# A change to a kernel

A Trainium2 kernel in Tile for eight cores. Each change is traced through the code before it is run; then its result is given, and at the end why.

## The reference

~~~python
import numpy as np
import jax
import jax.numpy as jnp
def _softmax(x, axis=-1):
    return jax.nn.softmax(x, axis=axis)
def _gelu(x):
    return jax.nn.gelu(x, approximate=True)
def _silu(x):
    return jax.nn.silu(x)
def _sigmoid(x):
    return jax.nn.sigmoid(x)
def _layernorm(x, axis=-1, eps=1e-5):
    m = jnp.mean(x, axis=axis, keepdims=True)
    v = jnp.var(x, axis=axis, keepdims=True)
    return (x - m) / jnp.sqrt(v + eps)
def _scatter_add(tgt, idx, src, axis=0):
    return tgt.at[idx].add(src)
def _segment_sum(src, seg, n):
    return jax.ops.segment_sum(src, seg, n)
kernel_name = 'mk_conv_attn_hybrid_d2_conv_nchw128_cc7736'
def setup_float32(seed: int = 0):
    np.random.seed(seed)
    _w = jnp.asarray
    def _rec_inputs():
        import jax
        import jax.numpy as jnp
        _gk = jax.random.key(0)
        x = -0.0002928 + 1 * jax.random.normal(jax.random.fold_in(_gk, 1), (32, 128, 32, 32), jnp.float32)
        return x
    x = _rec_inputs()
    def _L0_conv_setup():
        import jax, jax.numpy as jnp
        import numpy as np
        PAD = 1
        key = jax.random.key(0)
        k1, k2, k3 = jax.random.split(key, 3)
        N, C, F, H, W, HH, WW = (32, 128, 128, 32, 32, 3, 3)
        x = jax.random.normal(k1, (N, C, H, W), dtype=jnp.float32)
        weight = jax.random.normal(k2, (F, C, HH, WW), dtype=jnp.float32) * 0.05
        bias = jax.random.normal(k3, (F,), dtype=jnp.float32) * 0.05
        return {'x': x, 'weight': weight, 'bias': bias}
    _L0_conv_all = _L0_conv_setup()
    _L0_conv_in = {k: v for k, v in _L0_conv_all.items() if k in ('weight', 'bias', )}
    del _L0_conv_all
    def _L1_attn_setup():
        import jax, jax.numpy as jnp
        import numpy as np
        SCALE = 0.1
        TEMP = 0.5
        EPS = 1e-06
        key = jax.random.key(0)
        k1, = jax.random.split(key, 1)
        x = jax.random.normal(k1, (4, 4096, 128), dtype=jnp.float32)
        ln_weight = jnp.ones((128,), dtype=jnp.float32)
        ln_bias = jnp.zeros((128,), dtype=jnp.float32)
        return {'x': x, 'ln_weight': ln_weight, 'ln_bias': ln_bias}
    _L1_attn_all = _L1_attn_setup()
    _L1_attn_in = {k: v for k, v in _L1_attn_all.items() if k in ('ln_weight', 'ln_bias', )}
    del _L1_attn_all
    def _L1_ffn_setup():
        import jax, jax.numpy as jnp
        import numpy as np
        B, N, D, C, E, K = (8, 8192, 128, 128, 8, 2)
        key = jax.random.key(0)
        k0, k1, k2 = jax.random.split(key, 3)
        x = jax.random.normal(k0, (B, N, D), dtype=jnp.float32)
        router_w = jax.random.normal(k1, (D, E), dtype=jnp.float32) * 0.05
        router_b = jnp.zeros((E,), dtype=jnp.float32)
        expert_w = jax.random.normal(k2, (E, D, C), dtype=jnp.float32) * (1.0 / np.sqrt(D))
        expert_b = jnp.zeros((E, C), dtype=jnp.float32)
        return {'x': x, 'router_w': router_w, 'router_b': router_b, 'expert_w': expert_w, 'expert_b': expert_b}
    _L1_ffn_all = _L1_ffn_setup()
    _L1_ffn_in = {k: v for k, v in _L1_ffn_all.items() if k in ('router_w', 'router_b', 'expert_w', 'expert_b', )}
    del _L1_ffn_all
    return {
        "x": x,
        "L0_conv_weight": _L0_conv_in["weight"],
        "L0_conv_bias": _L0_conv_in["bias"],
        "L1_attn_ln_weight": _L1_attn_in["ln_weight"],
        "L1_attn_ln_bias": _L1_attn_in["ln_bias"],
        "L1_ffn_router_w": _L1_ffn_in["router_w"],
        "L1_ffn_router_b": _L1_ffn_in["router_b"],
        "L1_ffn_expert_w": _L1_ffn_in["expert_w"],
        "L1_ffn_expert_b": _L1_ffn_in["expert_b"],
    }
def reference_float32(x, L0_conv_weight, L0_conv_bias, L1_attn_ln_weight, L1_attn_ln_bias, L1_ffn_router_w, L1_ffn_router_b, L1_ffn_expert_w, L1_ffn_expert_b):
    import jax
    import jax.numpy as jnp
    def _L0_conv_ref(x, weight, bias):
        import jax, jax.numpy as jnp
        import numpy as np
        PAD = 1
        N, C, H, W = x.shape
        F, _, HH, WW = weight.shape
        pad = PAD
        out_H = H - HH + 1 + 2 * pad
        out_W = W - WW + 1 + 2 * pad
        HHH = max(out_H, HH)
        WWW = max(out_W, WW)
        init_H = H + 2 * pad + HHH - 1
        init_W = W + 2 * pad + WWW - 1
        xp = jnp.pad(x, ((0, 0), (0, 0), (pad, init_H - pad - H), (pad, init_W - pad - W)))
        wp = jnp.pad(weight, ((0, 0), (0, 0), (0, init_H - HH), (0, init_W - WW)))
        xf = jnp.fft.rfft2(xp)
        wf = jnp.fft.rfft2(wp)
        of = jnp.einsum('nchw,fchw->nfhw', xf, jnp.conj(wf))
        out = jnp.fft.irfft2(of, s=(init_H, init_W))[..., :out_H, :out_W]
        return out + bias[None, :, None, None]
    def _L1_attn_ref(x, ln_weight, ln_bias):
        import jax, jax.numpy as jnp
        import numpy as np
        SCALE = 0.1
        TEMP = 0.5
        EPS = 1e-06
        xn = x / jnp.maximum(jnp.linalg.norm(x, axis=-1, keepdims=True), 1e-12)
        sim = jnp.einsum('bnd,bmd->bnm', xn, xn) / TEMP
        sim = jax.nn.softmax(sim, axis=-1)
        sim = sim + jax.nn.softmax(sim, axis=-2)
        x_neg = jnp.einsum('bnm,bmd->bnd', sim, x)
        y = x - SCALE * x_neg
        mu = jnp.mean(y, axis=-1, keepdims=True)
        var = jnp.mean((y - mu) ** 2, axis=-1, keepdims=True)
        out = (y - mu) / jnp.sqrt(var + EPS) * ln_weight + ln_bias
        return out
    def _L1_ffn_ref(x, router_w, router_b, expert_w, expert_b):
        import jax, jax.numpy as jnp
        import numpy as np
        B, N, D, C, E, K = (8, 8192, 128, 128, 8, 2)
        router_probs = jax.nn.softmax(x @ router_w + router_b, axis=-1)
        top_p, top_i = jax.lax.top_k(router_probs, K)
        top_p = top_p / jnp.sum(top_p, axis=-1, keepdims=True)
        expert_out = jnp.einsum('bnd,edc->bnec', x, expert_w) + expert_b
        gathered = jnp.take_along_axis(expert_out, top_i[..., None], axis=2)
        return jnp.einsum('bnk,bnkc->bnc', top_p, gathered)
    def _gn(v, G=32, eps=1e-5):
        B_, C_, H_, W_ = v.shape
        g = v.reshape(B_, G, C_ // G, H_, W_)
        m = jnp.mean(g, axis=(2, 3, 4), keepdims=True)
        s = jnp.var(g, axis=(2, 3, 4), keepdims=True)
        return ((g - m) / jnp.sqrt(s + eps)).reshape(v.shape)
    def _ln_c(v, eps=1e-6):
        m = jnp.mean(v, axis=1, keepdims=True)
        s = jnp.var(v, axis=1, keepdims=True)
        return (v - m) / jnp.sqrt(s + eps)
    def _ln_t(v, eps=1e-5):
        m = jnp.mean(v, axis=-1, keepdims=True)
        s = jnp.var(v, axis=-1, keepdims=True)
        return (v - m) / jnp.sqrt(s + eps)
    def _to_tokens(v):
        B_, C_, H_, W_ = v.shape
        return v.reshape(B_, C_, H_ * W_).transpose(0, 2, 1)
    def _from_tokens(t, like):
        B_, C_, H_, W_ = like.shape
        return t.transpose(0, 2, 1).reshape(B_, C_, H_, W_)
    x = x + _L0_conv_ref(_gn(x), L0_conv_weight, L0_conv_bias)
    t = _to_tokens(x)
    t = t + _L1_attn_ref(_ln_t(t), L1_attn_ln_weight, L1_attn_ln_bias)
    t = t + _L1_ffn_ref(_ln_t(t), L1_ffn_router_w, L1_ffn_router_b, L1_ffn_expert_w, L1_ffn_expert_b)
    x = _from_tokens(t, x)
    return x
_drawn_inputs = setup_float32
def setup_float32(seed=0):
    import zlib
    import numpy as np
    out = dict(_drawn_inputs(seed))
    spreads = {'L1_attn_ln_weight': (1.0, 0.2),
     'L1_attn_ln_bias': (0.0, 0.1),
     'L1_ffn_router_b': (0.0, 0.1),
     'L1_ffn_expert_b': (0.0, 0.342)}
    factors = {}
    for name, (base, spread) in spreads.items():
        noise = np.random.default_rng([zlib.crc32(name.encode()), seed]).standard_normal(out[name].shape)
        drawn = base * np.exp(spread * noise) if base else spread * noise
        out[name] = jnp.asarray(drawn.astype(out[name].dtype))
    for name, factor in factors.items():
        out[name] = (out[name] * factor).astype(out[name].dtype)
    return out
def setup_inputs():
    return {k: jnp.asarray(v).astype(jnp.bfloat16) for k, v in setup_float32(0).items()}
def reference(**inputs):
    out = reference_float32(**{k: v.astype(jnp.float32) for k, v in inputs.items()})
    return jax.tree.map(lambda v: v.astype(jnp.bfloat16), out)
~~~

## The kernel

This version passes the check below.

~~~python
import math
from contextlib import nullcontext
from concourse import bass, mybir
from concourse.libnrt import CoreAddress, get_dma_mask_from_physical
from concourse.masks import make_identity
from concourse.replica_groups import logical_to_physical_core_id
ACTF = mybir.ActivationFunctionType
ALU = mybir.AluOpType
AX = mybir.AxisListType
F32 = mybir.dt.float32
BF16 = mybir.dt.bfloat16
LN2 = math.log(2.0)
PSB = {"S": 2, "pa": 3, "m": 1}
def input_shard_spec():
    return {"x": (("core_a", "core_b", "hbm"), None, None, None)}
def kernel(tc, ins, outs):
    nc = tc.nc
    PE, ACT, DVE, POOL, SP = nc.tensor, nc.scalar, nc.vector, nc.gpsimd, nc.sync
    NI = 4
    out = outs[0]
    out_v = out[:, :, :, :].rearrange("(r i) c h w -> i c r (h w)", i=NI)
    def bc(ap, shape):
        return ap.broadcast_to(shape)
    with (
        tc.sbuf_pool(name="const", bufs=1) as cp,
        tc.sbuf_pool(name="big", bufs=2) as bp,
        tc.sbuf_pool(name="mid", bufs=2) as mp,
        tc.sbuf_pool(name="small", bufs=3) as sp,
        tc.tile_pool(name="dram", bufs=4, space=bass.MemoryType.DRAM) as dp,
        tc.psum_pool(name="ps", bufs=1) as pp,
    ):
        ACT.preload_act_table_set("natural_log_exp_and_others")
        xr = cp.tile([128, NI, 1024], BF16, name="xr")
        def load_x(i):
            SP.dma_start(out=xr[:, i, :], in_=ins["x"][i].rearrange("c h w -> c (h w)"))
        load_x(0)
        wf = cp.tile([128, 128, 9], BF16, name="wf")
        ACT.dma_start(out=wf[:], in_=ins["L0_conv_weight"][:, :, :, :].rearrange("f c i j -> f c (i j)"))
        ident = cp.tile([128, 128], BF16, name="ident")
        make_identity(nc, ident[:])
        grp = cp.tile([128, 128], F32, name="grp")
        POOL.memset(grp[:], 0.25)
        g3 = grp[:].rearrange("p (a b) -> p a b", b=4)
        POOL.affine_select(out=g3, in_=g3, compare_op=ALU.is_ge, fill=0.0, base=0, pattern=[[-4, 32], [0, 4]], channel_multiplier=1)
        POOL.affine_select(out=g3, in_=g3, compare_op=ALU.is_ge, fill=0.0, base=3, pattern=[[4, 32], [0, 4]], channel_multiplier=-1)
        cbias = {}
        for v in (1e-5, 18 * LN2, 1e-6):
            t = cp.tile([128, 1], F32, name="c%d" % len(cbias))
            POOL.memset(t[:], float(v))
            cbias[v] = t
        xps = []
        for k in range(2):
            t = cp.tile([128, 3, 34, 32], BF16, name="xp%d" % k)
            DVE.memset(t[:, :, 0, :], 0.0)
            DVE.memset(t[:, :, 33, :], 0.0)
            DVE.memset(t[:, 0, :, 0:1], 0.0)
            DVE.memset(t[:, 2, :, 31:32], 0.0)
            xps.append(t)
        rows = {}
        for nm, key, n in (("cb", "L0_conv_bias", 128), ("lw", "L1_attn_ln_weight", 128), ("lb", "L1_attn_ln_bias", 128), ("rb", "L1_ffn_router_b", 8)):
            t = cp.tile([128, n], BF16, name=nm)
            ACT.dma_start(out=t[:], in_=ins[key][:].unsqueeze(0).broadcast_to([128, n]))
            rows[nm] = t
        for i in range(1, NI):
            load_x(i)
        we = cp.tile([128, 8, 128], BF16, name="we")
        ACT.dma_start(out=we[:], in_=ins["L1_ffn_expert_w"][:, :, :].rearrange("e d c -> d e c"))
        rw = cp.tile([128, 8], BF16, name="rw")
        ACT.dma_start(out=rw[:], in_=ins["L1_ffn_router_w"][:, :])
        evs = [cp.tile([128, 7, 512], BF16, name="ev%d" % k) for k in range(4)]
        gcount = [0]
        st = [dict(parts=[]) for _ in range(NI)]
        def group_norm(imgs, on_act):
            n, nm = len(imgs), imgs[0]
            mv = sp.tile([128, n, 2], F32, name="mv%d" % nm, bufs=1)
            for k, i in enumerate(imgs):
                if on_act:
                    junk = mp.tile([128, 1024], BF16, name="junk", tag="xn", bufs=1)
                    ACT.activation(junk[:], xr[:, i, :], ACTF.Identity, scale=1.0 / 1024, accum_out=mv[:, k, 0:1])
                    ACT.activation(junk[:], xr[:, i, :], ACTF.Square, scale=1.0 / 32, accum_out=mv[:, k, 1:2])
                else:
                    gs = sp.tile([128, 2, 6], F32, name="gs%d" % nm, bufs=1)
                    for h in range(2):
                        DVE.bn_stats(out=gs[:, h, :], in_=xr[:, i, 512 * h : 512 * h + 512])
                    DVE.bn_aggr(out=mv[:, k, :], in_=gs[:].rearrange("p a b -> p (a b)"))
                    DVE.scalar_tensor_tensor(out=mv[:, k, 1:2], in0=mv[:, k, 0:1], scalar=mv[:, k, 0:1], in1=mv[:, k, 1:2], op0=ALU.mult, op1=ALU.add)
            yield
            pg = pp.tile([128, n, 2], F32, name="pg", tag="m", bufs=1)
            PE.matmul(pg[:].rearrange("p a b -> p (a b)"), grp[:], mv[:].rearrange("p a b -> p (a b)"))
            gm = sp.tile([128, n, 2], F32, name="gm%d" % nm, bufs=1)
            DVE.tensor_copy(out=gm[:], in_=pg[:])
            gv = sp.tile([128, n], F32, name="gv%d" % nm, bufs=1)
            DVE.tensor_tensor(out=gv[:], in0=gm[:, :, 0], in1=gm[:, :, 0], op=ALU.mult)
            DVE.tensor_tensor(out=gv[:], in0=gm[:, :, 1], in1=gv[:], op=ALU.subtract)
            gl = sp.tile([128, n], F32, name="gl%d" % nm, bufs=1)
            ACT.activation(gl[:], gv[:], ACTF.Ln, bias=cbias[1e-5][:])
            gr = sp.tile([128, n], F32, name="gr%d" % nm, bufs=1)
            ACT.activation(gr[:], gl[:], ACTF.Exp, scale=-0.5)
            gb = sp.tile([128, n], F32, name="gb%d" % nm, bufs=1)
            DVE.scalar_tensor_tensor(out=gb[:], in0=gm[:, :, 0], scalar=-1.0, in1=gr[:], op0=ALU.mult, op1=ALU.mult)
            for k, i in enumerate(imgs):
                st[i].update(gsc=gr[:, k : k + 1], gbi=gb[:, k : k + 1])
        def ln_stats(src, n, pre):
            bs = sp.tile([128, n, 6], F32, name=pre + "bs")
            mv = sp.tile([128, n, 2], F32, name=pre + "mv")
            for b in range(n):
                DVE.bn_stats(out=bs[:, b, :], in_=src[:, b, :])
                DVE.bn_aggr(out=mv[:, b, :], in_=bs[:, b, :])
            return mv
        def rstd_of(mv, n, eps, pre):
            lv = sp.tile([128, n], F32, name=pre + "lv")
            ACT.activation(lv[:], mv[:, :, 1], ACTF.Ln, bias=cbias[eps][:])
            r = sp.tile([128, n], F32, name=pre + "r")
            ACT.activation(r[:], lv[:], ACTF.Exp, scale=-0.5)
            return r
        def a_conv(i):
            d = st[i]
            xp = xps[i % 2]
            x3 = xr[:, i, :].rearrange("p (h w) -> p h w", w=32)
            for eng, j, o0, i0, n in ((DVE, 1, 0, 0, 32), (POOL, 0, 1, 0, 31), (DVE, 2, 0, 1, 31)):
                d["xl" + eng.engine.name] = eng.tensor_scalar(out=xp[:, j, 1:33, o0 : o0 + n], in0=x3[:, :, i0 : i0 + n], scalar1=d["gsc"], scalar2=d["gbi"], op0=ALU.mult, op1=ALU.add)
            t = mp.tile([128, 8, 128], F32, name="t", bufs=3)
            bs = sp.tile([128, 8, 6], F32, name="abs")
            mv = sp.tile([128, 8, 2], F32, name="amv")
            d.update(t=t, mv=mv)
            for h in range(0, 8, 2):
                pc = pp.tile([128, 2, 128], F32, name="pc", tag="pa", bufs=3)
                for k in range(2):
                    b = h + k
                    PE.matmul(pc[:, k, :], xr[:, i, 128 * b : 128 * b + 128], ident[:], start=True, stop=False)
                    for tap in (1, 4, 7, 2, 5, 8, 0, 3, 6):
                        ti, tj = divmod(tap, 3)
                        PE.matmul(pc[:, k, :], xp[:, tj, 4 * b + ti : 4 * b + ti + 4, :].rearrange("p a b -> p (a b)"), w["wt"][:, tap, :], start=False, stop=(tap == 6))
                    if k == 0:
                        yield
                DVE.tensor_tensor(out=t[:, h : h + 2, :], in0=pc[:], in1=bc(rows["cb"][:].unsqueeze(1), [128, 2, 128]), op=ALU.add)
                for b in range(h, h + 2):
                    DVE.bn_stats(out=bs[:, b, :], in_=t[:, b, :])
                    DVE.bn_aggr(out=mv[:, b, :], in_=bs[:, b, :])
                yield
        def a_chain(i):
            d = st[i]
            t, mv = d["t"], d["mv"]
            lv = sp.tile([128, 2, 8], F32, name="alv")
            DVE.tensor_scalar(out=lv[:, 0, :], in0=mv[:, :, 1], scalar1=1e-5, scalar2=None, op0=ALU.add)
            DVE.scalar_tensor_tensor(out=lv[:, 1, :], in0=lv[:, 0, :], scalar=1e-24 / 128, in1=mv[:, :, 1], op0=ALU.mult, op1=ALU.max)
            lq = sp.tile([128, 2, 8], F32, name="alq")
            ACT.activation(lq[:], lv[:], ACTF.Ln, scale=2.0**36)
            rs = sp.tile([128, 2, 8], F32, name="ars")
            ACT.activation(rs[:], lq[:], ACTF.Exp, scale=-0.5, bias=cbias[18 * LN2][:])
            rstd, xs = rs[:, 0, :], rs[:, 1, :]
            nmu = sp.tile([128, 8], F32, name="nmu")
            DVE.tensor_scalar(out=nmu[:], in0=mv[:, :, 0], scalar1=-1.0, scalar2=None, op0=ALU.mult)
            xb = sp.tile([128, 8], F32, name="xb")
            DVE.tensor_tensor(out=xb[:], in0=nmu[:], in1=xs, op=ALU.mult)
            xn = mp.tile([128, 8, 128], BF16, name="xn", bufs=1)
            z = mp.tile([128, 8, 128], BF16, name="z")
            zab = mp.tile([128, 8, 2, 128], BF16, name="zab")
            for b in range(5, 8):
                ACT.activation(xn[:, b, :], t[:, b, :], ACTF.Identity, scale=xs[:, b : b + 1], bias=xb[:, b : b + 1])
            for b in range(5):
                DVE.tensor_scalar(out=xn[:, b, :], in0=t[:, b, :], scalar1=mv[:, b, 0:1], scalar2=xs[:, b : b + 1], op0=ALU.subtract, op1=ALU.mult)
            nM = sp.tile([128, 8], F32, name="nM")
            DVE.tensor_tensor(out=nM[:], in0=xs, in1=xs, op=ALU.mult)
            DVE.scalar_tensor_tensor(out=nM[:], in0=nM[:], scalar=-2.0, in1=mv[:, :, 1], op0=ALU.mult, op1=ALU.mult)
            eM = sp.tile([128, 2, 8], F32, name="eM")
            ACT.activation(eM[:, 0, :], nM[:], ACTF.Exp, scale=-1.0)
            ACT.activation(eM[:, 1, :], nM[:], ACTF.Exp, scale=1.0)
            rA = sp.tile([128, 8], F32, name="rA")
            DVE.tensor_tensor(out=rA[:], in0=rstd, in1=eM[:, 0, :], op=ALU.mult)
            for b in range(8):
                POOL.tensor_scalar(out=z[:, b, :], in0=t[:, b, :], scalar1=nmu[:, b : b + 1], scalar2=rstd[:, b : b + 1], op0=ALU.add, op1=ALU.mult)
            for b in range(8):
                if i == 0:
                    DVE.tensor_scalar(out=zab[:, b, 0, :], in0=z[:, b, :], scalar1=eM[:, 0, b : b + 1], scalar2=None, op0=ALU.mult)
                    continue
                POOL.tensor_scalar(out=zab[:, b, 0, :], in0=t[:, b, :], scalar1=nmu[:, b : b + 1], scalar2=rA[:, b : b + 1], op0=ALU.add, op1=ALU.mult)
            POOL.tensor_tensor(out=t[:], in0=t[:], in1=bc(rows["lb"][:].unsqueeze(1), [128, 8, 128]), op=ALU.add)
            yield
            pt = pp.tile([128, 8, 128], BF16, name="pt", tag="S", bufs=2)
            for b in range(8):
                PE.transpose(pt[:, b, :], xn[:, b, :], ident[:])
            xnT = mp.tile([128, 1024], BF16, name="xnT")
            ACT.copy(xnT[:], pt[:].rearrange("p a b -> p (a b)"))
            d.update(xnT=xnT, nM=nM, eM=eM, z=z, zab=zab, tb=t)
        def stage_b(i):
            d = st[i]
            E = bp.tile([128, 8, 1024], BF16, name="E")
            rsum = sp.tile([128, 8], F32, name="rsum")
            ri = sp.tile([128, 8], F32, name="ri")
            xnT = d["xnT"]
            for m in range(8):
                ps = pp.tile([128, 1024], F32, name="ps", tag="S", bufs=2)
                for h in range(2):
                    PE.matmul(ps[:, 512 * h : 512 * h + 512], xnT[:, 128 * m : 128 * m + 128], xnT[:, 512 * h : 512 * h + 512])
                ACT.activation(E[:, m, :], ps[:], ACTF.Exp, scale=2.0 / 128, bias=d["nM"][:, m : m + 1], accum_out=rsum[:, m : m + 1])
                if m % 2 == 1:
                    DVE.reciprocal(out=ri[:, m - 1 : m + 1], in_=rsum[:, m - 1 : m + 1])
                    for b in (m - 1, m):
                        DVE.tensor_scalar(out=d["zab"][:, b, 1, :], in0=d["z"][:, b, :], scalar1=ri[:, b : b + 1], scalar2=-0.1, op0=ALU.mult, op1=ALU.mult)
                if m < 7:
                    yield
            sA = sp.tile([128, 8], F32, name="sA")
            DVE.scalar_tensor_tensor(out=sA[:], in0=ri[:], scalar=-0.1, in1=d["eM"][:, 1, :], op0=ALU.mult, op1=ALU.mult)
            d.update(E=E, sA=sA)
        def c_av(i, b0, n):
            d = st[i]
            E, z, zab, sA = d["E"], d["z"], d["zab"], d["sA"]
            u = mp.tile([128, n, 128], F32, name="u%d" % n, tag="u", bufs=2)
            y = mp.tile([128, n, 128], F32, name="y%d" % n, tag="y", bufs=3)
            bs = sp.tile([128, n, 6], F32, name="cbs%d" % n)
            mv = sp.tile([128, n, 2], F32, name="cmv%d" % n)
            for p in range(n // 2):
                pa = pp.tile([128, 2, 2, 128], F32, name="pa", tag="pa", bufs=3)
                for k in range(2):
                    q = 2 * p + k
                    nb = b0 + q
                    for m in range(8):
                        PE.matmul(pa[:, k].rearrange("p a b -> p (a b)"), E[:, m, 128 * nb : 128 * nb + 128], zab[:, m].rearrange("p a b -> p (a b)"), start=(m == 0), stop=False)
                    PE.matmul(pa[:, k, 1, :], ident[:], z[:, nb, :], start=False, stop=True)
                    if k == 0:
                        yield
                for k in range(2):
                    q = 2 * p + k
                    ACT.activation(u[:, q, :], pa[:, k, 0, :], ACTF.Copy, scale=sA[:, b0 + q : b0 + q + 1])
                yl = DVE.tensor_tensor(out=y[:, 2 * p : 2 * p + 2, :], in0=pa[:, :, 1, :], in1=u[:, 2 * p : 2 * p + 2, :], op=ALU.add)
                for q in (2 * p, 2 * p + 1):
                    DVE.bn_stats(out=bs[:, q, :], in_=y[:, q, :])
                    DVE.bn_aggr(out=mv[:, q, :], in_=bs[:, q, :])
                if p < n // 2 - 1:
                    yield
            d["parts"].append(dict(b0=b0, n=n, y=y, mv=mv))
            d["yl"] = yl
        def c_chain(i, part, dma=True):
            d = st[i]
            pd = d["parts"][part]
            b0, n, y, mv = pd["b0"], pd["n"], pd["y"], pd["mv"]
            r2 = rstd_of(mv, n, 1e-6, "c%d" % n)
            nb2 = sp.tile([128, n], F32, name="nb2%d" % n)
            DVE.scalar_tensor_tensor(out=nb2[:], in0=mv[:, :, 0], scalar=-1.0, in1=r2[:], op0=ALU.mult, op1=ALU.mult)
            o = mp.tile([128, n, 128], BF16, name="o%d" % n, tag="o", bufs=2)
            t2b = mp.tile([128, n, 128], BF16, name="t2b%d" % n, tag="t2b", bufs=2)
            bs = sp.tile([128, n, 6], F32, name="ebs%d" % n)
            mv3 = sp.tile([128, n, 2], F32, name="emv%d" % n)
            nw = min(n, 4)
            for h in range(n // nw):
                sl = slice(nw * h, nw * h + nw)
                for b in range(nw * h, nw * h + nw):
                    if b % 2:
                        POOL.tensor_scalar(out=o[:, b, :], in0=y[:, b, :], scalar1=r2[:, b : b + 1], scalar2=nb2[:, b : b + 1], op0=ALU.mult, op1=ALU.add)
                    else:
                        ACT.activation(o[:, b, :], y[:, b, :], ACTF.Identity, scale=r2[:, b : b + 1], bias=nb2[:, b : b + 1])
                DVE.tensor_tensor(out=o[:, sl, :], in0=o[:, sl, :], in1=bc(rows["lw"][:].unsqueeze(1), [128, nw, 128]), op=ALU.mult)
                DVE.tensor_tensor(out=t2b[:, sl, :], in0=o[:, sl, :], in1=d["tb"][:, b0 + nw * h : b0 + nw * h + nw, :], op=ALU.add)
                for b in range(nw * h, nw * h + nw):
                    DVE.bn_stats(out=bs[:, b, :], in_=t2b[:, b, :])
                    pd["cl"] = DVE.bn_aggr(out=mv3[:, b, :], in_=bs[:, b, :])
            r3 = rstd_of(mv3, n, 1e-5, "e%d" % n)
            yield
            pt = pp.tile([128, n, 128], BF16, name="pt2", tag="m", bufs=1)
            for b in range(n):
                PE.transpose(pt[:, b, :], t2b[:, b, :], ident[:])
            t2T = mp.tile([128, n, 128], BF16, name="t2T%d" % n, tag="t2T", bufs=4)
            ACT.copy(t2T[:], pt[:])
            yield
            pl = pp.tile([128, n, 8], F32, name="pl", tag="m", bufs=1)
            for b in range(n):
                PE.matmul(pl[:, b, :], t2T[:, b, :], w["rwh"][:], start=True, stop=False)
                PE.matmul(pl[:, b, :], t2T[:, b, :], w["rwl"][:], start=False, stop=True)
            S8 = [128, n, 8]
            r3b = bc(r3[:].unsqueeze(2), S8)
            l = sp.tile(S8, F32, name="l%d" % n)
            for b in range(n):
                DVE.scalar_tensor_tensor(out=l[:, b, :], in0=pl[:, b, :], scalar=r3[:, b : b + 1], in1=w["rbt"][:], op0=ALU.mult, op1=ALU.add)
            mx = sp.tile(S8, F32, name="mx%d" % n)
            for b in range(n):
                DVE.max(out=mx[:, b, :], in_=l[:, b, :])
            dl = sp.tile([128, n, 9], F32, name="dl%d" % n)
            DVE.tensor_tensor(out=dl[:, :, 0:8], in0=l[:], in1=bc(mx[:, :, 0:1], S8), op=ALU.subtract)
            DVE.tensor_tensor(out=dl[:, :, 8:9], in0=mx[:, :, 1:2], in1=mx[:, :, 0:1], op=ALU.subtract)
            el = sp.tile([128, n, 9], F32, name="el%d" % n)
            ACT.activation(el[:], dl[:], ACTF.Exp)
            k1 = sp.tile(S8, F32, name="k1%d" % n)
            DVE.tensor_tensor(out=k1[:], in0=l[:], in1=bc(mx[:, :, 1:2], S8), op=ALU.is_ge)
            den = sp.tile([128, n, 1], F32, name="den%d" % n)
            DVE.tensor_scalar(out=den[:], in0=el[:, :, 8:9], scalar1=1.0, scalar2=None, op0=ALU.add)
            DVE.reciprocal(out=den[:], in_=den[:])
            DVE.tensor_tensor(out=k1[:], in0=k1[:], in1=el[:, :, 0:8], op=ALU.mult)
            g = sp.tile([128, 2, 8, 8], BF16, name="g%d" % n, bufs=2)
            if n < 8:
                POOL.memset(g[:], 0.0)
            DVE.tensor_tensor(out=k1[:], in0=k1[:], in1=bc(den[:], S8), op=ALU.mult)
            DVE.tensor_tensor(out=g[:, 0, :n, :], in0=k1[:], in1=r3b, op=ALU.mult)
            DVE.tensor_copy(out=g[:, 1, :n, :], in_=k1[:])
            pd.update(g=g, t2T=t2T, dma=dma)
            yield
            pgt = pp.tile([128, 128], BF16, name="pgt", tag="m", bufs=1)
            PE.transpose(pgt[:], g[:].rearrange("p a b e -> p (a b e)"), ident[:])
            gT = sp.tile([128, 128], BF16, name="gT")
            gl = DVE.tensor_copy(out=gT[:], in_=pgt[:])
            gbc = None
            if dma:
                gbc = bp.tile([128, 8, n, 128], BF16, name="gbc%d" % n, tag="gbc", bufs=4)
                gd = dp.tile([8, n, 128], BF16, name="gd%d" % n)
                SP.dma_start(out=gd[:, :, :].rearrange("e b t -> b e t"), in_=gT[0 : 8 * n, :])
                for h in range(2):
                    gl = SP.dma_start(out=gbc[:, 4 * h : 4 * h + 4].rearrange("p a b t -> p (a b t)"), in_=gd[4 * h : 4 * h + 4, :, :].rearrange("e b t -> (e b t)").unsqueeze(0).broadcast_to([128, 4 * n * 128]))
            pd.update(gT=gT, gbc=gbc, gl=gl)
        def gather(ev, ob, N):
            with tc.collective(replica_groups=[list(range(8))], shared_outs=[ev[:]], sems=1, alternate_barrier_sems=True) as cc:
                for arm in tc.SwitchCoreId([mybir.EngineType.Pool], n=256):
                    r = arm.logical % 8
                    base = arm.logical - r
                    phys = [logical_to_physical_core_id(base + k, arm.node_id_4) for k in range(8)]
                    masks = [get_dma_mask_from_physical(phys[k], phys[0]) for k in range(8)]
                    if r == 0:
                        cc.wait_entry_barrier(synchronizes=[ev[:]])
                        cc.wait_inc(cc.sems[0], sum(bin(m).count("1") for m in masks[1:]), acquire=[ev[:]], expected_ns=4000)
                    else:
                        dst = CoreAddress.from_physical(phys[0])
                        cc.remote_dma(ev[:, r - 1, :N], ob[:], remote_sem=cc.sems[0], pid=dst.pnc, routing_id=dst.rid, dma_engine_mask=masks[r])
        def experts(pf, t2T, gT, zs, nb, b0, es):
            if 0 in es:
                PE.matmul(pf[:], ident[:], t2T, start=True, stop=False, skip_group_check=True)
                for k in range(nb):
                    PE.matmul(pf[:, 128 * k : 128 * k + 128], w["bsel"][:, b0 + k, :], gT[:], start=False, stop=False, skip_group_check=True)
            for e in es:
                PE.matmul(pf[:], w["wec"][:, e, :], zs[:, e, :], start=False, stop=(e == 7), skip_group_check=True)
        def send(ob, N):
            ev = evs[gcount[0] % len(evs)]
            gcount[0] += 1
            gather(ev, ob, N)
            return ev
        def put(i, c0, N, ob, ev):
            SP.dma_start(out=out_v[i][:, 0, c0 : c0 + N], in_=ob[:])
            SP.dma_start(out=out_v[i][:, 1:8, c0 : c0 + N], in_=ev[:, :, :N])
        def stage_d(i, part, after, npool):
            pd = st[i]["parts"][part]
            gb = pd["gbc"][:].rearrange("p e b t -> p e (b t)")
            t2T = pd["t2T"][:].rearrange("p a b -> p (a b)")
            N = 512
            with tc.issue_after(after().ins):
                for e in range(0, 8 - npool, 2):
                    k = min(2, 8 - npool - e)
                    DVE.tensor_tensor(out=gb[:, e : e + k, :], in0=bc(t2T.unsqueeze(1), [128, k, N]), in1=gb[:, e : e + k, :], op=ALU.mult)
            for e in range(8 - npool, 8):
                POOL.tensor_tensor(out=gb[:, e, :], in0=t2T, in1=gb[:, e, :], op=ALU.mult)
            yield
            pf = pp.tile([128, N], F32, name="pf", tag="pa", bufs=3)
            experts(pf, t2T, pd["gT"], gb, 4, 0, range(8))
            ob = mp.tile([128, N], BF16, name="ob", tag="ob", bufs=4)
            ACT.copy(ob[:], pf[:])
            ev = send(ob, N)
            yield
            put(i, 128 * pd["b0"], N, ob, ev)
        def stage_e(i, part, b0, nb):
            pd = st[i]["parts"][part]
            N = 128 * nb
            g = pd["g"]
            t2T = pd["t2T"][:, b0 : b0 + nb, :].rearrange("p a b -> p (a b)")
            zs = bp.tile([128, 8, N], BF16, name="zs%d" % N, tag="gbc", bufs=4)
            q = 512 // N
            t2q = bc(t2T.unsqueeze(1), [128, q, N])
            def gates(e):
                pb = pp.tile([128, 2, q, N], F32, name="pb%d" % N, tag="S", bufs=2)
                for k in range(2 * q):
                    for b in range(nb):
                        PE.matmul(pb[:, k // q, k % q, 128 * b : 128 * b + 128], bc(g[:, 0, b0 + b, e + k : e + k + 1], [128, 128]), ident[:])
                DVE.tensor_tensor(out=zs[:, e : e + q, :], in0=pb[:, 0], in1=t2q, op=ALU.mult)
                z1 = zs[:, e + q : e + 2 * q, :]
                ACT.copy(z1, pb[:, 1])
                DVE.tensor_tensor(out=z1, in0=t2q, in1=z1, op=ALU.mult)
            gates(0)
            gates(2 * q)
            yield
            pf = pp.tile([128, N], F32, name="pf%d" % N, tag="pa", bufs=3)
            experts(pf, t2T, pd["gT"], zs, nb, b0, range(2 * q))
            if q == 1:
                gates(4)
                experts(pf, t2T, pd["gT"], zs, nb, b0, (2, 3))
                gates(6)
                experts(pf, t2T, pd["gT"], zs, nb, b0, (4, 5))
                experts(pf, t2T, pd["gT"], zs, nb, b0, (6, 7))
            else:
                experts(pf, t2T, pd["gT"], zs, nb, b0, (4, 5, 6, 7))
            ob = mp.tile([128, N], BF16, name="ob%d" % N, tag="ob", bufs=4)
            ACT.copy(ob[:], pf[:])
            ev = send(ob, N)
            yield
            put(i, 128 * (pd["b0"] + b0), N, ob, ev)
        def conv_weights():
            wt = cp.tile([128, 9, 128], BF16, name="wt")
            for t0 in range(0, 9, 8):
                n = min(8, 9 - t0)
                pw = pp.tile([128, 8, 128], BF16, name="pw", tag="S", bufs=2)
                for k in range(n):
                    PE.transpose(pw[:, k, :], wf[:, :, t0 + k], ident[:])
                ACT.copy(wt[:, t0 : t0 + n, :], pw[:, :n, :])
            w["wt"] = wt
        def other_weights():
            o128 = cp.tile([128, 128], BF16, name="o128")
            POOL.memset(o128[:], 1.0 / 128)
            wec = cp.tile([128, 8, 128], BF16, name="wec")
            for h in range(2):
                pm = pp.tile([128, 4, 128], F32, name="pm", tag="m", bufs=1)
                PE.matmul(pm[:].rearrange("p a b -> p (a b)"), o128[:], we[:, 4 * h : 4 * h + 4, :].rearrange("p a b -> p (a b)"))
                DVE.tensor_tensor(out=wec[:, 4 * h : 4 * h + 4, :], in0=we[:, 4 * h : 4 * h + 4, :], in1=pm[:], op=ALU.subtract)
                yield
            pm = pp.tile([128, 8], F32, name="pm", tag="m", bufs=1)
            PE.matmul(pm[:], o128[:], rw[:])
            rwc = cp.tile([128, 8], F32, name="rwc")
            rwh = cp.tile([128, 8], BF16, name="rwh")
            rwl = cp.tile([128, 8], BF16, name="rwl")
            DVE.tensor_tensor(out=rwc[:], in0=rw[:], in1=pm[:], op=ALU.subtract)
            DVE.tensor_copy(out=rwh[:], in_=rwc[:])
            DVE.tensor_tensor(out=rwl[:], in0=rwc[:], in1=rwh[:], op=ALU.subtract)
            tie = cp.tile([128, 8], F32, name="tie")
            POOL.iota(tie[:], [[1, 8]], base=0, channel_multiplier=0, allow_small_or_imprecise_dtypes=True)
            rbt = cp.tile([128, 8], F32, name="rbt")
            with tc.issue_after(st[1]["xlDVE"].ins):
                DVE.scalar_tensor_tensor(out=rbt[:], in0=tie[:], scalar=-1e-7, in1=rows["rb"][:], op0=ALU.mult, op1=ALU.add)
            bsel = cp.tile([128, 8, 128], BF16, name="bsel")
            POOL.memset(bsel[:], 0.0)
            for b in range(8):
                SP.dma_start(out=bsel[64 + 8 * b : 72 + 8 * b, b, :], in_=ins["L1_ffn_expert_b"][:, :])
            w.update(rwh=rwh, rwl=rwl, rbt=rbt, wec=wec, bsel=bsel)
        def steps(gen, n=100):
            for _ in range(n):
                try:
                    next(gen)
                except StopIteration:
                    return
        def mix(*gens):
            gens = list(gens)
            while gens:
                for g in list(gens):
                    try:
                        next(g)
                    except StopIteration:
                        gens.remove(g)
        w = {}
        G = dict(gn0=group_norm([0], False), gn1=group_norm([1], True), gn2=group_norm([2, 3], False), ow=other_weights())
        for i in range(NI):
            G["cv%d" % i], G["ac%d" % i], G["sb%d" % i] = a_conv(i), a_chain(i), stage_b(i)
            for k, c in enumerate("ab"):
                G["av%d%s" % (i, c)] = c_av(i, 4 * k, 4)
                G["cc%d%s" % (i, c)] = c_chain(i, k, dma=(i < 3))
        for i in range(2):
            for k, c in enumerate("ab"):
                G["d%d%s" % (i, c)] = stage_d(i, k, lambda i=i: st[i + 1]["yl"], 3)
        for k, c in enumerate("ab"):
            G["d2" + c] = stage_d(2, k, lambda k=k: st[3]["parts"][k]["cl"], 4)
        G["d3a"], G["d3b"], G["d3c"] = stage_e(3, 0, 0, 4), stage_e(3, 1, 0, 2), stage_e(3, 1, 2, 2)
        def go(plan):
            for tok in plan.split():
                name, _, n = tok.partition("*")
                for _ in range(int(n or 1)):
                    next(G[name], None)
        with tc.manual_schedule(engines={mybir.EngineType.PE}):
            go("gn0*2")
            conv_weights()
            go("gn1 cv0*4 gn1 cv0*5 ac0")
            with tc.issue_after(st[0]["xlDVE"].ins):
                go("gn2")
            go("cv1*3 ac0*2 sb0 gn2*2 sb0*2 cv1 sb0 cv1 cv1 sb0 cv1 cv1 ac1 sb0 cv1 cv2 sb0 cv2 cv2 ow sb0 cv2 cv2 ow ac1 cv2 cv2 ow*2 cv2 sb1 cv2 ac2")
            go("av0a sb1 av0a*2 sb1 av0a*2 cc0a sb1 av0b sb1 av0b ac2 sb1 av0b sb1 cc0a av0b*2 cc0b sb1")
            go("av1a cc0a sb2 av1a sb2 av1a cc0b sb2 av1a sb2 cc0a av1a cc1a cc0b sb2 av1b sb2 av1b sb2 av1b cc1a cc0b sb2 av1b cc1a av1b cc1b sb2*2")
            with tc.issue_after(st[1]["xlPool"].ins):
                for ev in evs:
                    for k in range(7):
                        POOL.memset(ev[:, k, :], 0.0)
            go("cv3*4 cc1b cv3*2 cc1a cv3*4 ac3 cc1b d0a*2 d0b av2a*2 cc1b ac3 d0b sb3")
            go("av2a sb3 av2a*2 d0a d0b cc2a sb3 av2b sb3 cc2a av2b sb3 av2b sb3 cc2a av2b*2 cc2b sb3*2 d1a*2 cc2a cc2b d1b")
            go("av3a cc2b av3a d1a d1b av3a*3 cc3a cc2b d1b av3b*2 cc3a av3b*3 cc3b cc3a d2a*2 cc3b cc3a cc3b d2b d3a d2b cc3b d2a d3a d2b d3b d3a d3b d3c d3b d3c d3c")
~~~

## The check

Each version is built for the chip and then run in the instruction-level simulator with its race detector on. The run must end, and the outputs must be finite and agree with the reference within bounds. A version can fail by a data race, a semaphore race, a deadlock, NaN or inf, wrong values, a read of memory that it has not written, or a refusal by the build. The simulator fills memory that was never written with NaN and refuses most reads of bytes that still belong to an earlier tile. Tile gives a tile its slot at its first write; tiles of one tag take their slots in the order in which the code first writes them, while other ready work may be reordered; a deadlock over slots is found when the kernel is built.

## Change 1, to the kernel above

~~~diff
--- before.py
+++ after.py
@@ -246,10 +246,7 @@
             for h in range(n // nw):
                 sl = slice(nw * h, nw * h + nw)
                 for b in range(nw * h, nw * h + nw):
-                    if b % 2:
-                        POOL.tensor_scalar(out=o[:, b, :], in0=y[:, b, :], scalar1=r2[:, b : b + 1], scalar2=nb2[:, b : b + 1], op0=ALU.mult, op1=ALU.add)
-                    else:
-                        ACT.activation(o[:, b, :], y[:, b, :], ACTF.Identity, scale=r2[:, b : b + 1], bias=nb2[:, b : b + 1])
+                    ACT.activation(o[:, b, :], y[:, b, :], ACTF.Identity, scale=r2[:, b : b + 1], bias=nb2[:, b : b + 1])
                 DVE.tensor_tensor(out=o[:, sl, :], in0=o[:, sl, :], in1=bc(rows["lw"][:].unsqueeze(1), [128, nw, 128]), op=ALU.mult)
                 DVE.tensor_tensor(out=t2b[:, sl, :], in0=o[:, sl, :], in1=d["tb"][:, b0 + nw * h : b0 + nw * h + nw, :], op=ALU.add)
                 for b in range(nw * h, nw * h + nw):
@@ -456,19 +453,20 @@
                 name, _, n = tok.partition("*")
                 for _ in range(int(n or 1)):
                     next(G[name], None)
-        with tc.manual_schedule(engines={mybir.EngineType.PE}):
-            go("gn0*2")
-            conv_weights()
-            go("gn1 cv0*4 gn1 cv0*5 ac0")
-            with tc.issue_after(st[0]["xlDVE"].ins):
-                go("gn2")
-            go("cv1*3 ac0*2 sb0 gn2*2 sb0*2 cv1 sb0 cv1 cv1 sb0 cv1 cv1 ac1 sb0 cv1 cv2 sb0 cv2 cv2 ow sb0 cv2 cv2 ow ac1 cv2 cv2 ow*2 cv2 sb1 cv2 ac2")
-            go("av0a sb1 av0a*2 sb1 av0a*2 cc0a sb1 av0b sb1 av0b ac2 sb1 av0b sb1 cc0a av0b*2 cc0b sb1")
-            go("av1a cc0a sb2 av1a sb2 av1a cc0b sb2 av1a sb2 cc0a av1a cc1a cc0b sb2 av1b sb2 av1b sb2 av1b cc1a cc0b sb2 av1b cc1a av1b cc1b sb2*2")
-            with tc.issue_after(st[1]["xlPool"].ins):
-                for ev in evs:
-                    for k in range(7):
-                        POOL.memset(ev[:, k, :], 0.0)
-            go("cv3*4 cc1b cv3*2 cc1a cv3*4 ac3 cc1b d0a*2 d0b av2a*2 cc1b ac3 d0b sb3")
-            go("av2a sb3 av2a*2 d0a d0b cc2a sb3 av2b sb3 cc2a av2b sb3 av2b sb3 cc2a av2b*2 cc2b sb3*2 d1a*2 cc2a cc2b d1b")
-            go("av3a cc2b av3a d1a d1b av3a*3 cc3a cc2b d1b av3b*2 cc3a av3b*3 cc3b cc3a d2a*2 cc3b cc3a cc3b d2b d3a d2b cc3b d2a d3a d2b d3b d3a d3b d3c d3b d3c d3c")
+        go("gn0*2")
+        conv_weights()
+        go("gn1 cv0*4 gn1 cv0*5 ac0")
+        go("cv1*3 ac0*2")
+        with tc.issue_after(st[0]["xlDVE"].ins):
+            go("gn2")
+        go("sb0*2 cv1 sb0 cv1 sb0 cv1 sb0 cv1 gn2*2 sb0 cv1 ac1 ow sb0 ow cv1 sb0 ow cv1 sb0 ow*2")
+        go("av0a*2 ac1 av0a sb1*2 av0a*2 sb1 cc0a av0b sb1 av0b sb1 av0b sb1 av0b*2 sb1 cc0b cv2 sb1")
+        go("cv2*2 cc0a cv2*3 cc0a cv2*3 ac2 av1a cc0b av1a cc0a*2 av1a cc0b av1a*2 ac2*2 cc1a")
+        with tc.issue_after(st[2]["xlPool"].ins):
+            for ev in evs:
+                for k in range(7):
+                    POOL.memset(ev[:, k, :], 0.0)
+        go("av1b sb2 av1b sb2 av1b sb2 cc0b*2 av1b*2 cc1b sb2 cv3*2 d0a sb2 cv3*2 cc1a sb2 cv3*2 sb2 cc1a cv3*3 sb2*2 ac3 d0b cc1b")
+        go("d0a cc1a*2 d0b cc1b av2a*2 ac3*2 sb3 av2a sb3 cc1b*2 d0a*2 d0b*2 av2a*2 cc2a sb3 av2b sb3 av2b sb3 av2b sb3 av2b*2 cc2b sb3*3")
+        go("d1a cc2a d1a d1b cc2a d1b av3a cc2b av3a cc2a*2 cc2b av3a*3 cc3a av3b*2 cc2b*2 d1a*2 d1b*2 av3b*3 cc3b")
+        go("cc3a cc3a cc3b cc3b cc3a cc3b d2a*2 d3a*2 d2b*2 d3b*2 d3c*2 d2a d2b d3a d3b d3c")
~~~

### Trace

1. The diff, hunk by hunk.
   - `c_chain`: all four `o[:, b, :]` writes move to `ACT.activation(... Identity ...)`. Before, odd b ran on POOL. Touches `o`, `y`, `r2`, `nb2`.
   - `tc.manual_schedule(engines={PE})` is removed, so PE work is no longer pinned to code order.
   - The plan strings are rewritten: order of first writes in tags `t`, `E`, `z`, `zab`, `xnT`, `xn`, `y`, `t2b`, `t2T`, `g`, `gT`, `gbc`, `ob`, and of the sends that index `evs`.
   - The memset of `evs` now follows `st[2]["xlPool"]`.

2. The ACT form. `scale=r2[:, b:b+1], bias=nb2[:, b:b+1]` with Identity computes r2*y+nb2, as the removed multiply-add did. The Trainium skill's ScalarE page gives exactly func(scale*in+bias) with per-partition operands. Both live in SBUF and were already used for even b. Values are unchanged.

3. Do the generators receive enough steps, each after its inputs? Steps needed: gn 2, cv 8 to do all work, ac 2, sb 8, av 4, cc 4, d 3, e 3, ow 3.
   - cv1: 3+4 = 7, then `sb0 cv1` makes 8, and `ac1` follows. cv2: 1+2+3+3 = 9 before `ac2`. cv3: 2+2+2+3 = 9 before `ac3`.
   - gn2: 1, then 2 more, before the first `cv2`. ow: third step before the first cc; `st[1]["xlDVE"]` exists from `cv1*3`.
   - `st[2]["xlPool"]` exists from the first `cv2`. `st[1]["yl"]` exists before `d0a`, and `gbc` of part 0a from the fourth cc0a step.
   No name is missing.

4. PE order inside one bank. `pc` is [128,2,128] F32, 1 KiB, one bank with two groups. Could the k=1 `start=True` slip into the k=0 group and clear its bits? The PSUM page of the Trainium skill warns that this loses the first group's partial sum. Both groups write one tile in one bank, and Tile tracks dependencies per bank, leaving two TensorE instructions in queue order. The k=0 chain therefore stays ahead of k=1; the same holds for `pa` and `pf`.

5. Slots by tag, in first-write order.
   - `t` (3): t3 needs t0, last read in cc0b step 1, before cv3. `E` (2): E2 after av0b, E3 after av1b. `z`, `zab` (2): ac2 after av0b, ac3 after av1b. `xn` (1): each ac step 1 follows the previous ac step 2.
   - `y` (3): y3b needs y2a, read by cc2a step 1, earlier. `t2b` (2): cc3b needs cc2b step 2, earlier. `t2T` and `gbc` (4): the fifth needs d0a step 2, earlier; zs3c, the ninth, needs gbc2a, released by d2a step 2. `g` (2): g3b needs cc2b step 4, earlier.
   - `gT` (3): order 0a,0b,1a,1b,2a,2b,3a,3b. gT3b takes the slot of gT2a, whose reader is `experts` in d2a step 2, written after cc3b step 4. Is that a cycle? d2a needs gbc2a, t2T2a, gT2a and a `pa` slot; none depends on gT3b. The DVE products are held only behind `cl`. This is ready work that may pass the waiting copy, so there is no cycle.

6. `ob` (4): order d0a,d0b,d1a,d1b,d2a,d3a,d2b,d3b,d3c. The ninth, d3c, needs the d2a slot, read by `SP.dma_start(out=out_v[i][:, 0, ...], in_=ob[:])` in put of d2a, which is written after d3c's send. That DMA reads only `ob` and writes a region of `out`; it does not read `ev`. It can run as soon as d2a's ACT copy is done. On the printed rules it may pass the blocked copy, though this is a real deadlock candidate if a collective's block holds later work back. The printed lines do not show that.

7. `evs`: are four fixed tiles enough for the new send order? They are `const` tiles with their own names, so there is no slot rotation; only code order gives meaning. `ev = evs[gcount[0] % len(evs)]` runs in the second step of d/e.
   - Sends: d0a 0, d0b 1, d1a 2, d1b 3, d2a 4→evs[0], d3a 5→evs[1], d2b 6→evs[2], d3b 7→evs[3], d3c 8→evs[0].
   - First round: d0a and d0b take step 3 in the `d0a*2 d0b*2` tokens, and d1a, d1b in `d1a*2 d1b*2`, all before send 4. Those puts come first.
   - Last round: `d2a*2 d3a*2 d2b*2 d3b*2 d3c*2 d2a d2b d3a d3b d3c`. d3c's second step performs send 8 into evs[0]. Only afterwards does the lone `d2a` token run `put(2, 0, 512, ob, ev)` with ev = evs[0].

8. Following that overwrite. d3c has N = 256, so `cc.remote_dma(ev[:, r - 1, :N], ob[:], ...)` replaces columns 0..255 of all seven slices. In code order, the put of d2a is the read after d3c's collective, so the tracked dependency makes `out_v[2][:, 1:8, 0:512] <- ev[:, :, :512]` wait for it. Columns 0..255 then carry image 3, tokens 768..1023; columns 256..511 still carry d2a. The read is ordered and the bytes were written, so this is neither a race nor NaN.
   The removed plan had `d2b cc3b d2a d3a ... d3b d3c d3c`, with d2a's third step before d3c's send; four buffers covered it. Here five sends are open at once over four buffers.
   Size: 7 of 8 cores' image 2, 256 of 1024 tokens, all channels, replaced by another image's normalized output of order one. Bounds would not absorb that.

9. The memset of `evs` after `xlPool` of image 2 precedes every send in code, and the collective names `ev` in `shared_outs`. It closes.

10. Weighing. The overwrite of evs[0] by the ninth send follows from code order on every schedule and yields finite, wrong output. The slot waits on `gT3b` and on the ninth `ob` have escape paths through independent ready work, so a build deadlock is second. The forecast is finite wrong values in image 2's first 256 tokens on the seven sending cores' rows.

Verdict before the run: it gives wrong values (chance of passing: 4 in 100).

### Result

The version gave wrong values.

~~~text
AssertionError: relative error 3.278915e-01 > 2e-2
assert 0.32789152547338235 < 0.02
~~~

## Trying a fix

Steps 7 and 8 found it. The 3.278915e-01 against 2e-2 fits 7/8 of the rows times 1/16 of their values replaced by independent ones: sqrt(2 * 7/128) is about 0.33. The repair here puts `d2a`'s third step before `d3c`'s send; no other buffer is reused unread.

~~~diff
--- before.py
+++ after.py
@@ -470,3 +470,3 @@
         go("d0a cc1a*2 d0b cc1b av2a*2 ac3*2 sb3 av2a sb3 cc1b*2 d0a*2 d0b*2 av2a*2 cc2a sb3 av2b sb3 av2b sb3 av2b sb3 av2b*2 cc2b sb3*3")
         go("d1a cc2a d1a d1b cc2a d1b av3a cc2b av3a cc2a*2 cc2b av3a*3 cc3a av3b*2 cc2b*2 d1a*2 d1b*2 av3b*3 cc3b")
-        go("cc3a cc3a cc3b cc3b cc3a cc3b d2a*2 d3a*2 d2b*2 d3b*2 d3c*2 d2a d2b d3a d3b d3c")
+        go("cc3a cc3a cc3b cc3b cc3a cc3b d2a*2 d3a*2 d2b*2 d3b*2 d2a d3c*2 d2b d3a d3b d3c")
~~~

The put of `d2a` now reads `evs[0]` in code order before send 8, whose collective names that buffer in `shared_outs`, so the new data must wait for the read. At most four sends are then open over four buffers, and the ninth `ob` finds its slot's last reader already written. The failing version built and ran to the comparison, and the predicted error matches, so a second fault is unlikely. The new wait between cores is the remaining risk. Chance of passing: 92 in 100.

The patched version passed the check.

The pass bears out the forecast: with the third `d2a` before `d3c*2`, no fault shows. The patched version was not run on a chip. It cures the fault, since `evs[0]` is read out before send 8 refills it. What it gives up is one overlap: that send can no longer run ahead of the put of `d2a`. The rest of the change stays, and the printed plan shows no other place to mend.

## Why change 1 failed

The rule comes from the code: `send` picks `ev = evs[gcount[0] % len(evs)]` over four fixed tiles, so a send's `put` must be written before the fourth send after it. Before the change the order of the plan string alone kept this; nothing in `send` or `put` checks it. A chip would store the same wrong tokens, since the failing program itself asks for them (not run).

The trace in hindsight. The forecast was right. Step 7 decided it by numbering the nine sends, and step 8 followed the bytes. Step 1 says that all four `o[:, b, :]` writes move to ACT; only the two odd ones do, since the even ones were there already. Step 8 wrongly says "another image's normalized output"; `experts` starts from `ident` times `t2T` and adds the gated experts, so it is the un-normalized residual sum of image 3. The size argument survives. Step 6 rested on unseen builder behaviour ("The printed lines do not show that"). The result settles it and the `gT3b` doubt of step 5: the failing version built and ran to a comparison. The patched version keeps the `gT` order, but writes the `put` of `d2a` before the ninth `ob`, so step 6's candidate is gone there.

To carry over. When a plan of interleaved generators is rewritten, number the sends that index a fixed ring of buffers modulo its length, and check that each buffer's `put` is written before the send that reuses it.
